# Adaptive layer norm, causal attention and gated channel mixing, per batch

A Trainium2 kernel in raw Bass, and a series of changes to it. Each change is traced through the code, then its result is given.

Each batch of 512 tokens by 256 channels is normalised, modulated, projected to queries, keys and values, put through causal attention with its row maximum subtracted, and then through a gated channel mix. `slots` runs a prologue, then two halves per batch (one per group of eight heads), a `Fori` loop that covers two batches a trip, and an epilogue. Each half `n` walks 22 positions: it computes scores and exponentials of `n`, prepares the next batch in `pre_step` and finishes the batch before in `post_step`. PE writes banks `PA` and `PB`, the score, maximum and value banks; ACT and DVE empty them, Pool masks `PT` and adds the last residual, and SP issues all transfers but the output store, which Pool issues. Only semaphore counts order the engines against each other: constant counts in the set-up, and counts tied to the batch or half index after it.

## The inputs

The reference program's inputs, by name, type and shape:

~~~text
L0_attn_query: float32 [16, 512, 256]
L0_attn_key: float32 [4, 512, 256]
L0_attn_value: float32 [4, 512, 256]
L0_attn_in_proj_weight: float32 [768, 256]
L0_attn_out_proj_weight: float32 [256, 256]
L0_ffn_W_r: float32 [256, 256]
L0_ffn_W_k: float32 [256, 256]
L0_ffn_W_v: float32 [256, 256]
L0_ffn_mu_r: float32 [256]
L0_ffn_mu_k: float32 [256]
L0_c: float32 [16, 256]
L0_wmod: float32 [256, 1536]
~~~

## The kernel

This version passes the check below.

~~~python
import concourse.bass as bass
from concourse import mybir
from contextlib import ExitStack
def adaln_attention_channel_mix_kernel(nc, x, qk_w, v_w, o_w, r_w, k_w, c_w, mu_r, mu_k, cond, mod_w, out):
    f32, bf16, i32 = mybir.dt.float32, mybir.dt.bfloat16, mybir.dt.int32
    ALU, ACT, AX = mybir.AluOpType, mybir.ActivationFunctionType, mybir.AxisListType
    B, T, E = x.shape
    P = 128
    TT = T // P
    EC = E // P
    H, D = 16, 16
    HS = P // D
    SL = H // HS
    HG = 4
    GS = HS // HG
    CT = 32
    NPC = 3
    KQ = 6 * D
    KS = KQ + 2
    RING = 4
    HT = sum(T - kb * P for kb in range(TT))
    SCALE = 1.0 / D ** 0.5
    EPS = 1e-5
    RSQRT_SEED = float(0x5f3759df)
    NEWTON = 3
    STATS_STEPS = 4 + 3 * NEWTON
    NEG = -1e30
    UM = 11
    UE = 10
    KBO = [0, T, 2 * T, T + 384]
    QR, KR = [(0, 3, 0), (3, 2, 0), (5, 1, 0)], [(0, 0), (1, 0), (2, 0), (3, 1), (4, 1), (5, 2)]
    NPOS = GS * UM
    PV_BEFORE, PV_THIS = 2, 14
    MAX_ENDS, MAXT_AT = 15, 16
    STATS1_AT, NORM1_AT, XNT_AT = 1, 2, (4, 5)
    QK_AT = (6, 2)
    HEADT_AT, ATTNT_AT, OUT_AT, NORM2_AT = (3, 5, 7, 9), (11, 13), (15, 17), 19
    XN2T_AT, DIFF_AT, MIX_AT, KEY_AT, REC_AT, VAL_AT = (1, 3), 4, (6, 7), (9, 11), (13, 15), (18, 20)
    def max_units(k):
        return range(min(NPOS, NPOS * k // MAX_ENDS), min(NPOS, NPOS * (k + 1) // MAX_ENDS))
    gate_dram = nc.dram_tensor("gate_rows", [B, 2 * E], f32, kind="Internal").ap()
    modc_dram = nc.dram_tensor("mod_columns", [B, P, 8], f32, kind="Internal").ap()
    q_dram = nc.dram_tensor("q_pieces", [RING, NPC, P, T], bf16, kind="Internal").ap()
    k_dram = nc.dram_tensor("k_pieces", [RING, NPC, P, T], bf16, kind="Internal").ap()
    m_dram = nc.dram_tensor("max_pieces", [RING, 2, HS, T], bf16, kind="Internal").ap()
    ctx = ExitStack()
    with ctx:
        def sb(name, shape, dt=f32):
            return ctx.enter_context(nc.sbuf_tensor(name, shape, dt))
        def sem(name):
            return ctx.enter_context(nc.semaphore(name))
        qk_sb = sb("qk_sb", [P, EC, 2 * E])
        v_sb = sb("v_sb", [P, EC, E])
        o_sb = sb("o_sb", [P, EC, E])
        r_sb = sb("r_sb", [P, EC, E])
        k_sb = sb("k_sb", [P, EC, E])
        c_sb = sb("c_sb", [P, EC, E])
        og_sb = sb("og_sb", [P, EC, E])
        cg_sb = sb("cg_sb", [P, EC, E])
        mu_sb = sb("mu_sb", [P, 2, EC])
        gate_sb = sb("gate_sb", [P, 2 * E])
        mpre = sb("mpre", [P, 8])
        mpost = sb("mpost", [P, 8])
        ident = sb("ident", [P, P])
        identb = sb("identb", [P, P], bf16)
        nidentb = sb("nidentb", [P, P], bf16)
        maskb = sb("maskb", [P, P], bf16)
        xin = sb("xin", [P, TT, E])
        st1 = sb("st1", [P, TT, 6])
        mv1 = sb("mv1", [P, TT, 2])
        nwt = sb("nwt", [P, 4, TT])
        rs1 = sb("rs1", [P, TT])
        nm1 = sb("nm1", [P, TT])
        hT = sb("hT", [P, EC, T])
        qsp = sb("qsp", [P, NPC, T], bf16)
        ksp = sb("ksp", [P, NPC, T], bf16)
        Qs = [sb(f"Qs{r}", [KS, HS, T], bf16) for r in range(RING)]
        Ks = [sb(f"Ks{r}", [KS, HS, T], bf16) for r in range(RING)]
        Va = [sb(f"Va{r}", [P, TT, HS, CT]) for r in range(RING)]
        rmax = sb("rmax", [P, TT, HS])
        mT = sb("mT", [HS, 2, T], bf16)
        PT = [sb(f"PT{g}", [P, HG, HT]) for g in range(GS)]
        oT = sb("oT", [P, SL * GS, T])
        pool_mark = sb("pool_mark", [P, 1])
        rec = sb("rec", [P, H])
        attn = sb("attn", [P, TT, E])
        aT = sb("aT", [P, EC, T])
        x1 = sb("x1", [P, TT, E])
        st2 = sb("st2", [P, TT, 6])
        mv2 = sb("mv2", [P, TT, 2])
        rs2 = sb("rs2", [P, TT])
        nm2 = sb("nm2", [P, TT])
        h2 = sb("h2", [P, EC, T + 1])
        xr = sb("xr", [P, EC, T])
        xk = sb("xk", [P, EC, T])
        ka = sb("ka", [P, EC, T])
        y = sb("y", [P, TT, E])
        mod_sb = sb_view(PT[0], P, EC, 6 * E)
        cond_sb = y[:, 0, 0:EC * B].rearrange("p (c b) -> p c b", c=EC)
        th_sb = y[:, 1, 0:EC * B].rearrange("p (c b) -> p c b", c=EC)
        sT = y[:, 2, 0:EC * B].rearrange("p (c b) -> p c b", c=EC)
        gr = [xr[0:B, 0, :], xr[0:B, 1, :], xk[0:B, 0, :], xk[0:B, 1, :]]
        modc = ka[:, 0, 0:B * 8].rearrange("p (b k) -> p b k", k=8)
        def bank(name):
            return ctx.enter_context(nc.psum_tensor(name, [P, 512], f32))
        ES = [bank(f"scores{i}") for i in range(2)]
        MX = [bank(f"maxed{i}") for i in range(2)]
        OT = [bank(f"pv{i}") for i in range(2)]
        PA = bank("pre_bank")
        PB = bank("post_bank")
        weights_loaded = sem("weights_loaded")
        cond_loaded = sem("cond_loaded")
        zeros_ready = sem("zeros_ready")
        ident_ready = sem("ident_ready")
        const_ready = sem("const_ready")
        bf_ready = sem("bf_ready")
        th_ready = sem("th_ready")
        silu_ready = sem("silu_ready")
        modc_full = sem("modc_full")
        modc_ready = sem("modc_ready")
        gate_full = sem("gate_full")
        gate_step = sem("gate_step")
        gate_ready = sem("gate_ready")
        mod_stored = sem("mod_stored")
        x_loaded = sem("x_loaded")
        mpre_loaded = sem("mpre_loaded")
        stats1_step = sem("stats1_step")
        rstd1_ready = sem("rstd1_ready")
        xn1_ready = sem("xn1_ready")
        xnT_full = sem("xnT_full")
        hT_done = sem("hT_done")
        q_full = sem("q_full")
        q_piece = sem("q_piece")
        k_full = sem("k_full")
        k_piece = sem("k_piece")
        v_full = sem("v_full")
        v_done = sem("v_done")
        q_stored = sem("q_stored")
        k_stored = sem("k_stored")
        stack_loaded = sem("stack_loaded")
        max_full = sem("max_full")
        max_read = sem("max_read")
        mT_full = sem("mT_full")
        m1_ready = sem("m1_ready")
        m2_ready = sem("m2_ready")
        m_stored = sem("m_stored")
        m_loaded = sem("m_loaded")
        sc_full = sem("sc_full")
        exp_done = sem("exp_done")
        masked = sem("masked")
        pv_full = sem("pv_full")
        oT_done = sem("oT_done")
        post_loaded = sem("post_loaded")
        gates_folded = sem("gates_folded")
        oTT_full = sem("oTT_full")
        rec_ready = sem("rec_ready")
        attn_done = sem("attn_done")
        aT_full = sem("aT_full")
        aT_done = sem("aT_done")
        o_full = sem("o_full")
        x1_done = sem("x1_done")
        stats2_step = sem("stats2_step")
        rstd2_ready = sem("rstd2_ready")
        xn2_ready = sem("xn2_ready")
        xn2T_full = sem("xn2T_full")
        h2_done = sem("h2_done")
        diff_done = sem("diff_done")
        mixed = sem("mixed")
        kp_full = sem("kp_full")
        relu_done = sem("relu_done")
        act_done = sem("act_done")
        rp_full = sem("rp_full")
        tanh_done = sem("tanh_done")
        vp_full = sem("vp_full")
        y_done = sem("y_done")
        out_added = sem("out_added")
        out_stored = sem("out_stored")
        block = ctx.enter_context(nc.Block())
        def later(count):
            return not isinstance(count, int) or count > 0
        def slots(e, prologue, half, epilogue):
            prologue()
            for i in range(SL):
                half(0, 0, i, True, False)
            with e.Fori(0, (B - 2) // 2) as pair:
                for k in range(2):
                    for i in range(SL):
                        half(2 * pair + 1 + k, (1 + k) % 2, i, False, False)
            for i in range(SL):
                half(B - 1, (B - 1) % 2, i, False, True)
            epilogue()
        def ring(par, i):
            return SL * par + i
        @block.sync
        def _(sp):
            sp.dma_start(xin[:, :, :], x[0].rearrange("(t p) e -> p t e", p=P)).then_inc(x_loaded, 16)
            sp.dma_start(cond_sb, cond.rearrange("(c p) b -> p c b", p=P)).then_inc(cond_loaded, 16)
            sp.dma_start(mod_sb, mod_w.rearrange("(c p) f -> p c f", p=P)).then_inc(cond_loaded, 16)
            for dst, src in ((qk_sb, qk_w), (v_sb, v_w), (o_sb, o_w), (r_sb, r_w), (k_sb, k_w), (c_sb, c_w)):
                sp.dma_start(dst[:, :, :], src.rearrange("(c p) f -> p c f", p=P)).then_inc(weights_loaded, 16)
            sp.dma_start(mu_sb[:, 0, :], mu_r).then_inc(weights_loaded, 16)
            sp.dma_start(mu_sb[:, 1, :], mu_k).then_inc(weights_loaded, 16)
            sp.wait_ge(modc_ready, 2)
            sp.dma_start(modc_dram.rearrange("b p k -> p b k"), modc).then_inc(mod_stored, 16)
            sp.wait_ge(gate_ready, 1)
            sp.dma_start(gate_dram, gr[3]).then_inc(mod_stored, 16)
            sp.wait_ge(mod_stored, 32)
            def load_mpre(b):
                if later(EC * b):
                    sp.wait_ge(hT_done, EC * b)
                sp.dma_start(mpre[:, :], modc_dram[b]).then_inc(mpre_loaded, 16)
            def load_x(b):
                if later(EC * b):
                    sp.wait_ge(xnT_full, EC * b)
                sp.dma_start(xin[:, :, :], x[b].rearrange("(t p) e -> p t e", p=P)).then_inc(x_loaded, 16)
                load_mpre(b)
            def stack(n, r):
                sp.wait_ge(q_piece, NPC * (n + 1))
                sp.dma_start(q_dram[r].rearrange("a p q -> p a q"), qsp[:, :, :]).then_inc(q_stored, 16)
                sp.wait_ge(k_piece, NPC * (n + 1))
                sp.dma_start(k_dram[r].rearrange("a p q -> p a q"), ksp[:, :, :]).then_inc(k_stored, 16)
                sp.wait_ge(q_stored, 16 * (n + 1))
                for j, cnt, a in QR:
                    src = q_dram[r, a:a + cnt].rearrange("a (d h) q -> (a d) (h q)", h=HS)
                    sp.dma_start(Qs[r][D * j:D * (j + cnt), :, :].rearrange("p h q -> p (h q)"), src)\
                      .then_inc(stack_loaded, 16)
                sp.wait_ge(k_stored, 16 * (n + 1))
                for j, a in KR:
                    src = k_dram[r, a].rearrange("(d h) q -> d (h q)", h=HS)
                    sp.dma_start(Ks[r][D * j:D * (j + 1), :, :].rearrange("p h q -> p (h q)"), src)\
                      .then_inc(stack_loaded, 16)
            def max_rows(n, r):
                sp.wait_ge(m2_ready, n + 1)
                sp.dma_start(m_dram[r].rearrange("a h q -> h a q"), mT[:, :, :]).then_inc(m_stored, 16)
                sp.wait_ge(m_stored, 16 * (n + 1))
                sp.dma_start(Qs[r][KQ:KS, :, :].rearrange("p h q -> p (h q)"),
                             m_dram[r].rearrange("a h q -> a (h q)")).then_inc(m_loaded, 16)
            def post_loads(b):
                if later(b):
                    sp.wait_ge(out_added, b)
                sp.dma_start(gate_sb[:, :], bcast_rows(gate_dram, b, P)).then_inc(post_loaded, 16)
                sp.dma_start(mpost[:, :], modc_dram[b]).then_inc(post_loaded, 16)
                sp.dma_start(x1[:, :, :], x[b].rearrange("(t p) e -> p t e", p=P)).then_inc(post_loaded, 16)
            def prologue():
                load_mpre(0)
                stack(0, 0)
                sp.wait_ge(stack_loaded, 16 * (len(QR) + len(KR)))
                stack(1, 1)
                max_rows(0, 0)
            def half(b, par, i, first, last):
                n = SL * b + i
                if i == 0:
                    if not last:
                        load_x(b + 1)
                    if not first:
                        post_loads(b - 1)
                if not last:
                    stack(n + 2, ring(1 - par, i))
                if i == 0:
                    max_rows(n + 1, ring(par, 1))
                elif not last:
                    max_rows(n + 1, ring(1 - par, 0))
            def epilogue():
                post_loads(B - 1)
            slots(sp, prologue, half, epilogue)
            sp.wait_ge(out_stored, 16 * B)
        @block.tensor
        def _(pe):
            mm = nc.tensor.matmul
            pe.wait_ge(cond_loaded, 32)
            pe.wait_ge(silu_ready, 1)
            for k, blk in enumerate((0, 1, 3, 4)):
                for co in range(EC):
                    for c in range(EC):
                        last = mm(PA[:, (EC * k + co) * B:(EC * k + co + 1) * B],
                                  mod_sb[:, c, blk * E + co * P:blk * E + (co + 1) * P], sT[:, c, :],
                                  start=(c == 0), stop=(c == EC - 1))
            last.then_inc(modc_full, 1)
            for k, blk in enumerate((2, 5)):
                for c in range(EC):
                    last = mm(PB[0:B, k * E:(k + 1) * E], sT[:, c, :], mod_sb[:, c, blk * E:(blk + 1) * E],
                              start=(c == 0), stop=(c == EC - 1))
            last.then_inc(gate_full, 1)
            pe.wait_ge(modc_ready, 2)
            pe.wait_ge(gate_step, 1)
            pe.wait_ge(weights_loaded, 16 * 8)
            pe.wait_ge(const_ready, 1)
            pe.wait_ge(bf_ready, 1)
            def xn_transpose(b, c):
                if c == 0:
                    pe.wait_ge(xn1_ready, b + 1)
                    if later(SL * b - 1):
                        pe.wait_ge(m2_ready, SL * b - 1)
                else:
                    pe.wait_ge(hT_done, EC * b + c)
                for t in range(TT):
                    last = nc.tensor.transpose(PA[:, t * P:(t + 1) * P], xin[:, t, c * P:(c + 1) * P], ident[:, :])
                last.then_inc(xnT_full, 1)
            def project_piece(b, i, which, j):
                n = SL * b + i
                full, piece, sp_tile = (q_full, q_piece, qsp) if which == 0 else (k_full, k_piece, ksp)
                if j == 0:
                    if which == 1:
                        pe.wait_ge(q_piece, NPC * (n + 1))
                    elif i == 0:
                        pe.wait_ge(hT_done, EC * (b + 1))
                    else:
                        if later(n):
                            pe.wait_ge(v_done, n)
                        if later(n - 1):
                            pe.wait_ge(m2_ready, n - 1)
                    for c in range(EC):
                        last = mm(PA[:, :], qk_sb[:, c, which * E + i * P:which * E + (i + 1) * P], hT[:, c, :],
                                  start=(c == 0), stop=(c == EC - 1))
                else:
                    pe.wait_ge(piece, NPC * n + j)
                    last = mm(PA[:, :], nidentb[:, :], sp_tile[:, j - 1, :], start=False, stop=True,
                              skip_group_check=True)
                last.then_inc(full, 1)
            def project_v(n, i):
                pe.wait_ge(k_piece, NPC * (n + 1))
                for t in range(TT):
                    for c in range(EC):
                        last = mm(PA[:, t * P:(t + 1) * P], hT[:, c, t * P:(t + 1) * P],
                                  v_sb[:, c, i * P:(i + 1) * P], start=(c == 0), stop=(c == EC - 1))
                last.then_inc(v_full, 1)
            def max_unit(n, r, u):
                if u == 0:
                    pe.wait_ge(stack_loaded, 16 * (len(QR) + len(KR)) * (n + 1))
                if later(GS * UM * n + u - 1):
                    pe.wait_ge(max_read, GS * UM * n + u - 1)
                bankt = MX[u % 2]
                h0, nh, qb = max_parts(u)
                w = (qb + 1) * P
                for k in range(nh):
                    mm(bankt[:, k * w:(k + 1) * w], Qs[r][0:KQ, h0 + k, qb * P:(qb + 1) * P],
                       Ks[r][0:KQ, h0 + k, 0:w], start=(k == 0), stop=False, skip_group_check=True)
                for k in range(nh):
                    last = mm(bankt[:, (k + 1) * w - P:(k + 1) * w], identb[:, :], maskb[:, :],
                              start=False, stop=(k == nh - 1), skip_group_check=True)
                last.then_inc(max_full, 1)
            def max_transpose(n):
                pe.wait_ge(max_read, GS * UM * (n + 1))
                pe.wait_ge(v_done, min(n + 2, SL * B) if isinstance(n, int) else n + 2)
                for qb in range(TT):
                    last = nc.tensor.transpose(PA[0:HS, qb * P:(qb + 1) * P], rmax[:, qb, :], ident[:, :])
                last.then_inc(mT_full, 1)
            def score_unit(n, r, u):
                if u == 0:
                    pe.wait_ge(m_loaded, 16 * (n + 1))
                if later(GS * UE * n + u - 1):
                    pe.wait_ge(exp_done, GS * UE * n + u - 1)
                at = 0
                for h, kb in score_parts(u):
                    w = T - kb * P
                    last = mm(ES[u % 2][:, at:at + w], Ks[r][:, h, kb * P:(kb + 1) * P], Qs[r][:, h, kb * P:T],
                              start=True, stop=True)
                    at += w
                last.then_inc(sc_full, 1)
            def pv(n, r, g):
                pe.wait_ge(v_done, n + 1)
                if later(GS * n + g - 1):
                    pe.wait_ge(oT_done, GS * n + g - 1)
                for kb in range(TT):
                    pe.wait_ge(masked, TT * (GS * n + g) + kb + 1)
                    w = T - kb * P
                    for h in range(HG):
                        last = mm(OT[g][CT * h:CT * (h + 1), kb * P:T], Va[r][:, kb, HG * g + h, :],
                                  PT[g][:, h, KBO[kb]:KBO[kb] + w], start=(kb == 0), stop=(kb == TT - 1))
                last.then_inc(pv_full, 1)
            def head_transpose(b, t):
                if t == 0:
                    pe.wait_ge(oT_done, SL * GS * (b + 1))
                    if later(2 * b):
                        pe.wait_ge(y_done, 2 * b)
                else:
                    pe.wait_ge(attn_done, TT * b + t)
                for g in range(SL * GS):
                    last = nc.tensor.transpose(PB[:, g * P:(g + 1) * P], oT[:, g, t * P:(t + 1) * P], ident[:, :])
                last.then_inc(oTT_full, 1)
            def attn_transpose(b, c):
                if c == 0:
                    pe.wait_ge(attn_done, TT * (b + 1))
                else:
                    pe.wait_ge(aT_done, EC * b + c)
                for t in range(TT):
                    last = nc.tensor.transpose(PB[:, t * P:(t + 1) * P], attn[:, t, c * P:(c + 1) * P], ident[:, :])
                last.then_inc(aT_full, 1)
            def token_product(actT, w, j):
                for t in (2 * j, 2 * j + 1):
                    for c in range(EC):
                        last = mm(PB[:, (t % 2) * E:(t % 2 + 1) * E], actT[:, c, t * P:(t + 1) * P], w[:, c, :],
                                  start=(c == 0), stop=(c == EC - 1))
                return last
            def out_project(b, j):
                if j == 0:
                    pe.wait_ge(aT_done, EC * (b + 1))
                    pe.wait_ge(gates_folded, 2 * b + 1)
                else:
                    pe.wait_ge(x1_done, 2 * b + j)
                token_product(aT, og_sb, j).then_inc(o_full, 1)
            def xn2_transpose(b, c):
                if c == 0:
                    pe.wait_ge(xn2_ready, b + 1)
                else:
                    pe.wait_ge(h2_done, EC * b + c)
                for t in range(TT):
                    last = nc.tensor.transpose(PB[:, t * P:(t + 1) * P], attn[:, t, c * P:(c + 1) * P], ident[:, :])
                last.then_inc(xn2T_full, 1)
            def key_project(b, co):
                if co == 0:
                    pe.wait_ge(mixed, 2 * b + 1)
                else:
                    pe.wait_ge(relu_done, EC * b + co)
                for c in range(EC):
                    last = mm(PB[:, :], k_sb[:, c, co * P:(co + 1) * P], xk[:, c, :],
                              start=(c == 0), stop=(c == EC - 1))
                last.then_inc(kp_full, 1)
            def receptance_project(b, j):
                if j == 0:
                    pe.wait_ge(mixed, 2 * b + 2)
                    pe.wait_ge(relu_done, EC * (b + 1))
                else:
                    pe.wait_ge(tanh_done, 2 * b + j)
                token_product(xr, r_sb, j).then_inc(rp_full, 1)
            def value_project(b, j):
                if j == 0:
                    pe.wait_ge(tanh_done, 2 * (b + 1))
                    pe.wait_ge(act_done, EC * (b + 1))
                    pe.wait_ge(gates_folded, 2 * b + 2)
                else:
                    pe.wait_ge(y_done, 2 * b + j)
                token_product(ka, cg_sb, j).then_inc(vp_full, 1)
            def pre_step(b, i, k):
                k0 = QK_AT[i]
                if i == 0 and k in XNT_AT:
                    xn_transpose(b, XNT_AT.index(k))
                if k0 <= k < k0 + 3:
                    project_piece(b, i, 0, k - k0)
                elif k0 + 3 <= k < k0 + 6:
                    project_piece(b, i, 1, k - k0 - 3)
                elif k == k0 + 6:
                    project_v(SL * b + i, i)
            def post_step(b, i, k):
                if i == 0:
                    if k in HEADT_AT:
                        head_transpose(b, HEADT_AT.index(k))
                    elif k in ATTNT_AT:
                        attn_transpose(b, ATTNT_AT.index(k))
                    elif k in OUT_AT:
                        out_project(b, OUT_AT.index(k))
                else:
                    if k in XN2T_AT:
                        xn2_transpose(b, XN2T_AT.index(k))
                    elif k in KEY_AT:
                        key_project(b, KEY_AT.index(k))
                    elif k in REC_AT:
                        receptance_project(b, REC_AT.index(k))
                    elif k in VAL_AT:
                        value_project(b, VAL_AT.index(k))
            def prologue():
                for i in range(SL):
                    for k in range(NPOS):
                        pre_step(0, i, k)
                for u in range(GS * UM):
                    max_unit(0, 0, u)
                max_transpose(0)
            def half(b, par, i, first, last):
                n = SL * b + i
                r, rn = ring(par, i), ring(par, 1) if i == 0 else ring(1 - par, 0)
                for k in range(NPOS):
                    g, u = divmod(k, UM)
                    if i == 0 or not last:
                        for m in max_units(k):
                            max_unit(n + 1, rn, m)
                    if u < UE:
                        score_unit(n, r, UE * g + u)
                    if k == PV_BEFORE and not (first and i == 0):
                        pv(n - 1, (r - 1) % RING, 1)
                    if k == PV_THIS:
                        pv(n, r, 0)
                    if not last:
                        pre_step(b + 1, i, k)
                    if k == MAXT_AT and (i == 0 or not last):
                        max_transpose(n + 1)
                    if not first:
                        post_step(b - 1, i, k)
            def epilogue():
                pv(SL * B - 1, RING - 1, 1)
                for i in range(SL):
                    for k in range(NPOS):
                        post_step(B - 1, i, k)
            slots(pe, prologue, half, epilogue)
        @block.scalar
        def _(act):
            fn = nc.scalar.activation
            act.wait_ge(cond_loaded, 32)
            fn(th_sb, cond_sb, ACT.Tanh, scale=0.5).then_inc(th_ready, 1)
            def norm1(b):
                act.wait_ge(rstd1_ready, b + 1)
                for t in range(TT):
                    last = fn(xin[:, t, :], xin[:, t, :], ACT.Identity, bias=nm1[:, t:t + 1], scale=rs1[:, t:t + 1])
                last.then_inc(xn1_ready, 1)
            def modulate1(b, c):
                act.wait_ge(xnT_full, EC * b + c + 1)
                act.wait_ge(mpre_loaded, 16 * (b + 1))
                if c == 0:
                    if later(SL * b):
                        act.wait_ge(v_full, SL * b)
                fn(hT[:, c, :], PA[:, :], ACT.Identity, bias=mpre[:, c:c + 1], scale=mpre[:, EC + c:EC + c + 1])\
                    .then_inc(hT_done, 1)
            def piece(n, which, j):
                full, done, tile, stored = ((q_full, q_piece, qsp, q_stored) if which == 0 else
                                            (k_full, k_piece, ksp, k_stored))
                act.wait_ge(full, NPC * n + j + 1)
                if j == 0:
                    if later(16 * n):
                        act.wait_ge(stored, 16 * n)
                fn(tile[:, j, :], PA[:, :], ACT.Copy).then_inc(done, 1)
            def max_piece(n):
                act.wait_ge(mT_full, n + 1)
                if later(16 * n):
                    act.wait_ge(m_stored, 16 * n)
                fn(mT[:, 0, :], PA[0:HS, :], ACT.Copy, scale=-1.0).then_inc(m1_ready, 1)
            def exp_unit(n, u):
                g, v = divmod(u, UE)
                act.wait_ge(sc_full, GS * UE * n + u + 1)
                if v == 0:
                    if later(GS * n + g - 1):
                        act.wait_ge(pv_full, GS * n + g - 1)
                pair, w = divmod(v, 5)
                if w < 4:
                    h, part = 2 * pair + w // 2, w % 2
                    fn(PT[g][:, h, part * T:(part + 1) * T], ES[u % 2][:, :], ACT.Exp, scale=SCALE)\
                        .then_inc(exp_done, 1)
                else:
                    fn(PT[g][:, 2 * pair:2 * pair + 2, 2 * T:HT], ES[u % 2][:, :].rearrange("p (h q) -> p h q", h=2),
                       ACT.Exp, scale=SCALE).then_inc(exp_done, 1)
            def take_pv(n, b, i, g):
                act.wait_ge(pv_full, GS * n + g + 1)
                if later(TT * b):
                    act.wait_ge(oTT_full, TT * b)
                fn(oT[:, GS * i + g, :], OT[g][:, :], ACT.Copy).then_inc(oT_done, 1)
            def take_attn(b, c):
                act.wait_ge(aT_full, EC * b + c + 1)
                fn(aT[:, c, :], PB[:, :], ACT.Copy).then_inc(aT_done, 1)
            def norm2(b):
                act.wait_ge(rstd2_ready, b + 1)
                for t in range(TT):
                    last = fn(attn[:, t, :], x1[:, t, :], ACT.Identity, bias=nm2[:, t:t + 1], scale=rs2[:, t:t + 1])
                last.then_inc(xn2_ready, 1)
            def modulate2(b, c):
                act.wait_ge(xn2T_full, EC * b + c + 1)
                if later(2 * b):
                    act.wait_ge(mixed, 2 * b)
                fn(h2[:, c, 1:T + 1], PB[:, :], ACT.Identity, bias=mpost[:, 4 + c:5 + c],
                   scale=mpost[:, 6 + c:7 + c]).then_inc(h2_done, 1)
            def relu(b, c):
                act.wait_ge(kp_full, EC * b + c + 1)
                if later(2 * b):
                    act.wait_ge(vp_full, 2 * b)
                fn(ka[:, c, :], PB[:, :], ACT.Relu).then_inc(relu_done, 1)
            def receptance(b, j):
                act.wait_ge(rp_full, 2 * b + j + 1)
                if later(16 * b):
                    act.wait_ge(out_stored, 16 * b)
                fn(y[:, 2 * j:2 * j + 2, :], PB[:, :].rearrange("p (t e) -> p t e", t=2), ACT.Tanh, scale=0.5)\
                    .then_inc(tanh_done, 1)
            def pre_step(b, i, k):
                k0 = QK_AT[i]
                if i == 0 and k == NORM1_AT:
                    norm1(b)
                if i == 0 and k in XNT_AT:
                    modulate1(b, XNT_AT.index(k))
                if k in (k0, k0 + 2):
                    piece(SL * b + i, 0, k - k0)
                elif k in (k0 + 3, k0 + 5):
                    piece(SL * b + i, 1, k - k0 - 3)
            def post_step(b, i, k):
                if i == 0:
                    if k in ATTNT_AT:
                        take_attn(b, ATTNT_AT.index(k))
                    elif k == NORM2_AT:
                        norm2(b)
                else:
                    if k in XN2T_AT:
                        modulate2(b, XN2T_AT.index(k))
                    elif k in KEY_AT:
                        relu(b, KEY_AT.index(k))
                    elif k in REC_AT:
                        receptance(b, REC_AT.index(k))
            def prologue():
                for i in range(SL):
                    for k in range(NPOS):
                        pre_step(0, i, k)
                max_piece(0)
            def half(b, par, i, first, last):
                n = SL * b + i
                for k in range(NPOS):
                    g, u = divmod(k, UM)
                    if u < UE:
                        exp_unit(n, UE * g + u)
                    if k == PV_BEFORE and not (first and i == 0):
                        if i == 0:
                            take_pv(n - 1, b - 1, 1, 1)
                        else:
                            take_pv(n - 1, b, 0, 1)
                    if k == PV_THIS:
                        take_pv(n, b, i, 0)
                    if not last:
                        pre_step(b + 1, i, k)
                    if k == MAXT_AT and (i == 0 or not last):
                        max_piece(n + 1)
                    if not first:
                        post_step(b - 1, i, k)
            def epilogue():
                take_pv(SL * B - 1, B - 1, 1, 1)
                for i in range(SL):
                    for k in range(NPOS):
                        post_step(B - 1, i, k)
            slots(act, prologue, half, epilogue)
        @block.vector
        def _(dve):
            v = nc.vector
            v.memset(h2[:, :, 0:1], 0.0)
            for r in range(RING):
                v.memset(Va[r][:, :, :, D:CT], 1.0)
            for r in range(RING):
                last = v.memset(Ks[r][KQ:KS, :, :], 1.0)
            last.then_inc(bf_ready, 1)
            dve.wait_ge(th_ready, 1)
            v.scalar_tensor_tensor(out=sT, in0=th_sb, scalar=1.0, in1=cond_sb, op0=ALU.add, op1=ALU.mult)\
                .then_inc(silu_ready, 1)
            dve.wait_ge(modc_full, 1)
            for k in range(4):
                src = PA[:, EC * k * B:EC * (k + 1) * B].rearrange("p (c b) -> p b c", c=EC)
                last = v.tensor_scalar(modc[:, :, EC * k:EC * (k + 1)], src, 0.5, float(k % 2), ALU.mult, ALU.add)
                if k >= 2:
                    last.then_inc(modc_ready, 1)
            dve.wait_ge(gate_full, 1)
            v.tensor_scalar(gr[0], PB[0:B, :], 0.5, None, ALU.mult).then_inc(gate_step, 1)
            dve.wait_ge(gate_step, 1)
            v.tensor_scalar(gr[1], gr[0], -1.0, None, ALU.mult).then_inc(gate_step, 1)
            dve.wait_ge(gate_step, 2)
            v.scalar_tensor_tensor(out=gr[2], in0=gr[0], scalar=0.25, in1=gr[1], op0=ALU.max, op1=ALU.max)\
                .then_inc(gate_step, 1)
            dve.wait_ge(gate_step, 3)
            v.tensor_scalar(gr[1], gr[0], 0.0, 2.0, ALU.is_ge, ALU.mult).then_inc(gate_step, 1)
            dve.wait_ge(gate_step, 4)
            v.scalar_tensor_tensor(out=gr[3], in0=gr[1], scalar=-1.0, in1=gr[2], op0=ALU.add, op1=ALU.mult)\
                .then_inc(gate_step, 1)
            dve.wait_ge(gate_step, 5)
            v.tensor_scalar(gr[3][:, E:2 * E], gr[3][:, E:2 * E], 0.5, None, ALU.mult).then_inc(gate_ready, 1)
            def stats(b, src, st, mv, rs, nm, step, ready):
                done = [STATS_STEPS * b]
                def link(ins):
                    ins.then_inc(step, 1)
                    done[0] = done[0] + 1
                    dve.wait_ge(step, done[0])
                for t in range(TT):
                    last = v.bn_stats(st[:, t, :], src[:, t, :])
                link(last)
                v.memset(nwt[:, 3, :], 0.0)
                for t in range(TT):
                    last = v.bn_aggr(mv[:, t, :], st[:, t, :])
                link(last)
                ve, nv, yy, t2 = (nwt[:, k, :] for k in range(4))
                link(v.tensor_scalar(ve, mv[:, :, 1], EPS, None, ALU.add))
                v.tensor_scalar(nv, ve, -0.5, None, ALU.mult)
                link(v.tensor_scalar(rs[:, :].bitcast(i32), ve.bitcast(i32), -0.5, RSQRT_SEED, ALU.mult, ALU.add))
                for _ in range(NEWTON):
                    link(v.tensor_tensor(yy, rs[:, :], rs[:, :], ALU.mult))
                    link(v.tensor_tensor(t2, yy, nv, ALU.mult))
                    link(v.scalar_tensor_tensor(out=rs[:, :], in0=t2, scalar=1.5, in1=rs[:, :], op0=ALU.add,
                                                op1=ALU.mult))
                v.scalar_tensor_tensor(out=nm[:, :], in0=mv[:, :, 0], scalar=-1.0, in1=rs[:, :], op0=ALU.mult,
                                       op1=ALU.mult).then_inc(ready, 1)
            def stats1(b):
                dve.wait_ge(x_loaded, 16 * (b + 1))
                if later(b):
                    dve.wait_ge(xn1_ready, b)
                stats(b, xin, st1, mv1, rs1, nm1, stats1_step, rstd1_ready)
            def piece(n, which, j):
                full, done, tile = (q_full, q_piece, qsp) if which == 0 else (k_full, k_piece, ksp)
                dve.wait_ge(full, NPC * n + j + 1)
                v.tensor_copy(tile[:, j, :], PA[:, :]).then_inc(done, 1)
            def take_v(n, r):
                dve.wait_ge(v_full, n + 1)
                if later(GS * (n - RING + 1)):
                    dve.wait_ge(pv_full, GS * (n - RING + 1))
                v.tensor_copy(Va[r][:, :, :, 0:D], PA[:, :].rearrange("p (t h d) -> p t h d", t=TT, h=HS))\
                    .then_inc(v_done, 1)
            def max_unit(n, u):
                dve.wait_ge(max_full, GS * UM * n + u + 1)
                if u == 0:
                    if later(n):
                        dve.wait_ge(mT_full, n)
                h0, nh, qb = max_parts(u)
                w = (qb + 1) * P
                v.reduce_max(rmax[:, qb, h0:h0 + nh], MX[u % 2][:, 0:nh * w].rearrange("p (h k) -> p h k", h=nh),
                             axis=AX.X).then_inc(max_read, 1)
            def max_piece(n):
                dve.wait_ge(m1_ready, n + 1)
                dve.wait_ge(mT_full, n + 1)
                v.scalar_tensor_tensor(out=mT[:, 1, :], in0=PA[0:HS, :], scalar=-1.0, in1=mT[:, 0, :], op0=ALU.mult,
                                       op1=ALU.subtract).then_inc(m2_ready, 1)
            def normalise(b, t):
                dve.wait_ge(oTT_full, TT * b + t + 1)
                heads = PB[:, :].rearrange("p (h c) -> p h c", c=CT)
                v.reciprocal(rec[:, :], heads[:, :, D]).then_inc(rec_ready, 1)
                dve.wait_ge(rec_ready, TT * b + t + 1)
                if t == 0:
                    if later(EC * b):
                        dve.wait_ge(xn2T_full, EC * b)
                v.tensor_tensor(attn[:, t, :].rearrange("p (h d) -> p h d", d=D), heads[:, :, 0:D],
                                rec[:, :].unsqueeze(2).to_broadcast([P, H, D]), ALU.mult).then_inc(attn_done, 1)
            def add_attention(b, j):
                dve.wait_ge(o_full, 2 * b + j + 1)
                dve.wait_ge(post_loaded, 48 * (b + 1))
                v.tensor_tensor(x1[:, 2 * j:2 * j + 2, :], PB[:, :].rearrange("p (t e) -> p t e", t=2),
                                x1[:, 2 * j:2 * j + 2, :], ALU.add).then_inc(x1_done, 1)
            def stats2(b):
                dve.wait_ge(x1_done, 2 * (b + 1))
                if later(b):
                    dve.wait_ge(xn2_ready, b)
                stats(b, x1, st2, mv2, rs2, nm2, stats2_step, rstd2_ready)
            def mix(b, which, dst):
                dve.wait_ge(diff_done, b + 1)
                dve.wait_ge(rp_full, 2 * b)
                for c in range(EC):
                    last = v.scalar_tensor_tensor(out=dst[:, c, :], in0=aT[:, c, :], scalar=mu_sb[:, which, c:c + 1],
                                                  in1=h2[:, c, 0:T], op0=ALU.mult, op1=ALU.add)
                last.then_inc(mixed, 1)
            def gate_value(b, j):
                dve.wait_ge(vp_full, 2 * b + j + 1)
                dve.wait_ge(tanh_done, 2 * b + j + 1)
                yj = y[:, 2 * j:2 * j + 2, :]
                v.scalar_tensor_tensor(out=yj, in0=yj, scalar=1.0, in1=PB[:, :].rearrange("p (t e) -> p t e", t=2),
                                       op0=ALU.add, op1=ALU.mult).then_inc(y_done, 1)
            def pre_step(b, i, k, r):
                k0 = QK_AT[i]
                n = SL * b + i
                if i == 0 and k == STATS1_AT:
                    stats1(b)
                if k == k0 + 1:
                    piece(n, 0, 1)
                elif k == k0 + 4:
                    piece(n, 1, 1)
                elif k == k0 + 6:
                    take_v(n, r)
            def post_step(b, i, k):
                if i == 0:
                    if k in HEADT_AT:
                        normalise(b, HEADT_AT.index(k))
                    elif k in OUT_AT:
                        add_attention(b, OUT_AT.index(k))
                        if k == OUT_AT[-1]:
                            stats2(b)
                else:
                    if k == MIX_AT[0]:
                        mix(b, 1, xk)
                    elif k == MIX_AT[1]:
                        mix(b, 0, xr)
                    elif k in VAL_AT:
                        gate_value(b, VAL_AT.index(k))
            dve.wait_ge(weights_loaded, 16 * 8)
            def prologue():
                for i in range(SL):
                    for k in range(NPOS):
                        pre_step(0, i, k, i)
                for u in range(GS * UM):
                    max_unit(0, u)
                max_piece(0)
            def half(b, par, i, first, last):
                n = SL * b + i
                for k in range(NPOS):
                    if i == 0 or not last:
                        for m in max_units(k):
                            max_unit(n + 1, m)
                    if not last:
                        pre_step(b + 1, i, k, ring(1 - par, i))
                    if k == MAXT_AT and (i == 0 or not last):
                        max_piece(n + 1)
                    if not first:
                        post_step(b - 1, i, k)
            def epilogue():
                for i in range(SL):
                    for k in range(NPOS):
                        post_step(B - 1, i, k)
            slots(dve, prologue, half, epilogue)
        @block.gpsimd
        def _(pool):
            g_ = nc.gpsimd
            g_.memset(ident[:, :], 0.0)
            g_.memset(pool_mark[:, :], 0.0)
            g_.memset(maskb[:, :], 0.0).then_inc(zeros_ready, 1)
            pool.wait_ge(zeros_ready, 1)
            g_.affine_select(out=ident[:, :], in_=ident[:, :], compare_op=ALU.not_equal, fill=1.0, base=0,
                             pattern=[[-1, P]], channel_multiplier=1).then_inc(ident_ready, 1)
            g_.affine_select(out=maskb[:, :], in_=maskb[:, :], compare_op=ALU.is_ge, fill=NEG, base=0,
                             pattern=[[-1, P]], channel_multiplier=1)
            pool.wait_ge(ident_ready, 1)
            g_.tensor_copy(identb[:, :], ident[:, :])
            g_.tensor_scalar(nidentb[:, :], ident[:, :], -1.0, None, ALU.mult).then_inc(const_ready, 1)
            pool.wait_ge(weights_loaded, 16 * 8)
            def mask(n, g):
                pool.wait_ge(exp_done, UE * (GS * n + g + 1))
                g_.tensor_tensor(pool_mark[:, :], pool_mark[:, :], pool_mark[:, :], ALU.mult)
                for kb in range(TT):
                    blk = PT[g][:, :, KBO[kb]:KBO[kb] + P]
                    g_.affine_select(out=blk, in_=blk, compare_op=ALU.is_ge, fill=0.0, base=0,
                                     pattern=[[0, HG], [1, P]], channel_multiplier=-1).then_inc(masked, 1)
            def fold_gates(b):
                pool.wait_ge(post_loaded, 48 * (b + 1))
                if later(2 * b):
                    pool.wait_ge(o_full, 2 * b)
                ga = gate_sb[:, 0:E].unsqueeze(1).to_broadcast([P, EC, E])
                gb = gate_sb[:, E:2 * E].unsqueeze(1).to_broadcast([P, EC, E])
                g_.tensor_tensor(og_sb[:, :, :], o_sb[:, :, :], ga, ALU.mult).then_inc(gates_folded, 1)
                if later(2 * b):
                    pool.wait_ge(vp_full, 2 * b)
                g_.tensor_tensor(cg_sb[:, :, :], c_sb[:, :, :], gb, ALU.mult).then_inc(gates_folded, 1)
            def diff(b):
                pool.wait_ge(h2_done, EC * (b + 1))
                pool.wait_ge(o_full, 2 * (b + 1))
                g_.tensor_tensor(aT[:, :, :], h2[:, :, 1:T + 1], h2[:, :, 0:T], ALU.subtract)\
                    .then_inc(diff_done, 1)
            def square(b, c):
                pool.wait_ge(relu_done, EC * b + c + 1)
                g_.tensor_tensor(ka[:, c, :], ka[:, c, :], ka[:, c, :], ALU.mult).then_inc(act_done, 1)
            def finish(b):
                pool.wait_ge(y_done, 2 * (b + 1))
                g_.tensor_tensor(y[:, :, :], y[:, :, :], x1[:, :, :], ALU.add).then_inc(out_added, 1)
                pool.wait_ge(out_added, b + 1)
                pool.dma_start(out[b].rearrange("(t p) e -> p t e", p=P), y[:, :, :]).then_inc(out_stored, 16)
            def post_step(b, i, k):
                if i == 0:
                    if k == 4:
                        fold_gates(b)
                else:
                    if k == DIFF_AT:
                        diff(b)
                    elif k in KEY_AT:
                        square(b, KEY_AT.index(k))
                    elif k == VAL_AT[-1]:
                        finish(b)
            def prologue():
                pass
            def half(b, par, i, first, last):
                n = SL * b + i
                for k in range(NPOS):
                    if k == 10:
                        mask(n, 0)
                    if not first:
                        post_step(b - 1, i, k)
                    if k == 21:
                        mask(n, 1)
            def epilogue():
                for i in range(SL):
                    for k in range(NPOS):
                        post_step(B - 1, i, k)
            slots(pool, prologue, half, epilogue)
def sb_view(tile, P, a, n):
    flat = tile[:, :, :].rearrange("p a b -> p (a b)")
    return flat[:, 0:a * n].rearrange("p (a n) -> p a n", a=a)
def bcast_rows(dram, b, P):
    return dram[b].unsqueeze(0).to_broadcast([P, dram.shape[1]])
def max_parts(u):
    g, v = divmod(u, 11)
    if v < 8:
        return 4 * g + v // 2, 1, 3 - v % 2
    if v < 10:
        return 4 * g + 2 * (v - 8), 2, 1
    return 4 * g, 4, 0
def score_parts(u):
    pair, w = divmod(u, 5)
    if w < 4:
        h = 2 * pair + w // 2
        return [(h, 0)] if w % 2 == 0 else [(h, 1), (h, 3)]
    return [(2 * pair, 2), (2 * pair + 1, 2)]
def kernel(**inputs):
    import numpy as _np
    import concourse.bacc as _bacc
    from concourse import mybir as _mybir
    from concourse.bass_utils import run_bass_kernel_spmd as _run
    a = {k: _np.asarray(v) for k, v in inputs.items()}
    E, D, H = 256, 16, 16
    in_w = a["L0_attn_in_proj_weight"].T
    qk = in_w[:, 0:2 * E].reshape(E, 2, 2, H // 2, D).transpose(0, 1, 2, 4, 3).reshape(E, 2 * E)
    arrays = {
        "x": a["L0_attn_query"], "qk_w": qk, "v_w": in_w[:, 2 * E:3 * E], "o_w": a["L0_attn_out_proj_weight"].T,
        "r_w": a["L0_ffn_W_r"].T, "k_w": a["L0_ffn_W_k"].T, "c_w": a["L0_ffn_W_v"].T,
        "mu_r": a["L0_ffn_mu_r"].reshape(2, 128).T, "mu_k": a["L0_ffn_mu_k"].reshape(2, 128).T,
        "cond": a["L0_c"].T, "mod_w": a["L0_wmod"],
    }
    arrays = {k: _np.ascontiguousarray(v) for k, v in arrays.items()}
    nc = _bacc.Bacc("TRN2", target_bir_lowering=False, num_devices=1)
    args = [nc.dram_tensor(k, v.shape, _mybir.dt.from_np(v.dtype), kind="ExternalInput").ap()
            for k, v in arrays.items()]
    out = nc.dram_tensor("out", a["L0_attn_query"].shape, _mybir.dt.float32, kind="ExternalOutput").ap()
    adaln_attention_channel_mix_kernel(nc, *args, out)
    r = _run(nc, [arrays], core_ids=[0])
    return r.results[0]["out"]
~~~

## The check

Each version is built for the chip and then run in the instruction-level simulator with its race detector on. The run must end, and the outputs must be finite and agree with the reference within bounds. A version can fail by a data race (a PSUM bank conflict among them), a semaphore race, a deadlock, NaN or inf, wrong values, a read of memory that it has not written, or a refusal by the build. The simulator fills memory that was never written with NaN and refuses most reads of bytes that still belong to an earlier tile.

## Change 1, to the kernel above

~~~diff
--- before.py
+++ after.py
@@ -30,11 +30,13 @@
     KBO = [0, T, 2 * T, T + 384]
     QR, KR = [(0, 3, 0), (3, 2, 0), (5, 1, 0)], [(0, 0), (1, 0), (2, 0), (3, 1), (4, 1), (5, 2)]
     NPOS = GS * UM
-    PV_BEFORE, PV_THIS = 2, 14
-    MAX_ENDS, MAXT_AT = 15, 16
-    STATS1_AT, NORM1_AT, XNT_AT = 1, 2, (4, 5)
-    QK_AT = (6, 2)
-    HEADT_AT, ATTNT_AT, OUT_AT, NORM2_AT = (3, 5, 7, 9), (11, 13), (15, 17), 19
+    PV_BEFORE, PV_THIS = 2, 13
+    MAX_ENDS, MAXT_AT = 15, 17
+    STATS1_AT, NORM1_AT, XNT_AT = 0, 2, (4, 5)
+    Q_AT = ((6, 8, 9), (2, 4, 6))
+    K_AT = ((11, 13, 14), (8, 10, 12))
+    V_AT = (15, 14)
+    HEADT_AT, ATTNT_AT, OUT_AT, NORM2_AT = (3, 5, 7, 8), (10, 12), (14, 16), 20
     XN2T_AT, DIFF_AT, MIX_AT, KEY_AT, REC_AT, VAL_AT = (1, 3), 4, (6, 7), (9, 11), (13, 15), (18, 20)
     def max_units(k):
         return range(min(NPOS, NPOS * k // MAX_ENDS), min(NPOS, NPOS * (k + 1) // MAX_ENDS))
@@ -432,14 +434,13 @@
                     pe.wait_ge(y_done, 2 * b + j)
                 token_product(ka, cg_sb, j).then_inc(vp_full, 1)
             def pre_step(b, i, k):
-                k0 = QK_AT[i]
                 if i == 0 and k in XNT_AT:
                     xn_transpose(b, XNT_AT.index(k))
-                if k0 <= k < k0 + 3:
-                    project_piece(b, i, 0, k - k0)
-                elif k0 + 3 <= k < k0 + 6:
-                    project_piece(b, i, 1, k - k0 - 3)
-                elif k == k0 + 6:
+                elif k in Q_AT[i]:
+                    project_piece(b, i, 0, Q_AT[i].index(k))
+                elif k in K_AT[i]:
+                    project_piece(b, i, 1, K_AT[i].index(k))
+                elif k == V_AT[i]:
                     project_v(SL * b + i, i)
             def post_step(b, i, k):
                 if i == 0:
@@ -567,15 +568,14 @@
                 fn(y[:, 2 * j:2 * j + 2, :], PB[:, :].rearrange("p (t e) -> p t e", t=2), ACT.Tanh, scale=0.5)\
                     .then_inc(tanh_done, 1)
             def pre_step(b, i, k):
-                k0 = QK_AT[i]
                 if i == 0 and k == NORM1_AT:
                     norm1(b)
-                if i == 0 and k in XNT_AT:
+                elif i == 0 and k in XNT_AT:
                     modulate1(b, XNT_AT.index(k))
-                if k in (k0, k0 + 2):
-                    piece(SL * b + i, 0, k - k0)
-                elif k in (k0 + 3, k0 + 5):
-                    piece(SL * b + i, 1, k - k0 - 3)
+                elif k in Q_AT[i] and k != Q_AT[i][1]:
+                    piece(SL * b + i, 0, Q_AT[i].index(k))
+                elif k in K_AT[i] and k != K_AT[i][1]:
+                    piece(SL * b + i, 1, K_AT[i].index(k))
             def post_step(b, i, k):
                 if i == 0:
                     if k in ATTNT_AT:
@@ -738,15 +738,14 @@
                 v.scalar_tensor_tensor(out=yj, in0=yj, scalar=1.0, in1=PB[:, :].rearrange("p (t e) -> p t e", t=2),
                                        op0=ALU.add, op1=ALU.mult).then_inc(y_done, 1)
             def pre_step(b, i, k, r):
-                k0 = QK_AT[i]
                 n = SL * b + i
                 if i == 0 and k == STATS1_AT:
                     stats1(b)
-                if k == k0 + 1:
+                if k == Q_AT[i][1]:
                     piece(n, 0, 1)
-                elif k == k0 + 4:
+                elif k == K_AT[i][1]:
                     piece(n, 1, 1)
-                elif k == k0 + 6:
+                elif k == V_AT[i]:
                     take_v(n, r)
             def post_step(b, i, k):
                 if i == 0:
@@ -842,7 +841,7 @@
                         diff(b)
                     elif k in KEY_AT:
                         square(b, KEY_AT.index(k))
-                    elif k == VAL_AT[-1]:
+                    elif k == NPOS - 1:
                         finish(b)
             def prologue():
                 pass
~~~

The change gives the projection pieces explicit position tables in place of `QK_AT`, shifts several other schedule positions, and moves `finish` to position `NPOS - 1`. Two things are to be checked: whether every handover of bank `PA` among `project_piece`, `project_v` and `max_transpose` is still covered by a wait in matching order on each engine, and whether `finish` ahead of `mask(n, 1)` on Pool closes no cycle of waits.

In half `n`, PE writes `PA` at 4, 5 (`xn_transpose`), 6, 8, 9, 11, 13, 14, 15 and 17 for `i == 0`, and at 2, 4, 6, 8, 10, 12, 14 and 17 for `i == 1`. ACT and DVE test the same tables: ACT takes the transposes and pieces 0 and 2, DVE takes piece 1 and `take_v`. The first write waits for `m2_ready` at n + 1, which follows both reads of `max_piece(n)`. Later ones wait for `hT_done`, for `NPC * n + j` copies (with the piece's own `n`), for three query copies, for three key copies, and `max_transpose(n + 1)` waits for `v_done` n + 3, the `take_v` of this half. Every overwrite stands behind its reader, in one order on all engines.

`finish(b - 1)` waits for `y_done` 2b, raised by `gate_value` at position 20 of `half(b, 1)`. Up to there PE needs masks only for `pv(n - 1, ..., 1)` at 2 and `pv(n, r, 0)` at 13. Pool issues those masks in the half before and at position 10. `mask(n, 1)` serves `pv(n, ..., 1)` in the next half, so `finish` waits for nothing behind it.

Verdict: it passes the check.

Result: the version passed the check.

## Change 2, on top of change 1

~~~diff
--- before.py
+++ after.py
@@ -31,13 +31,13 @@
     QR, KR = [(0, 3, 0), (3, 2, 0), (5, 1, 0)], [(0, 0), (1, 0), (2, 0), (3, 1), (4, 1), (5, 2)]
     NPOS = GS * UM
     PV_BEFORE, PV_THIS = 2, 13
-    MAX_ENDS, MAXT_AT = 15, 17
+    MAX_ENDS, MAXT_AT = 15, 16
     STATS1_AT, NORM1_AT, XNT_AT = 0, 2, (4, 5)
     Q_AT = ((6, 8, 9), (2, 4, 6))
     K_AT = ((11, 13, 14), (8, 10, 12))
     V_AT = (15, 14)
-    HEADT_AT, ATTNT_AT, OUT_AT, NORM2_AT = (3, 5, 7, 8), (10, 12), (14, 16), 20
-    XN2T_AT, DIFF_AT, MIX_AT, KEY_AT, REC_AT, VAL_AT = (1, 3), 4, (6, 7), (9, 11), (13, 15), (18, 20)
+    HEADT_AT, ATTNT_AT, OUT_AT = (3, 5, 7, 8), (10, 12), (14, 16)
+    NORM2_AT, XN2T_AT, DIFF_AT, MIX_AT, KEY_AT, REC_AT, VAL_AT = 1, (3, 5), 6, (8, 9), (11, 13), (15, 17), (19, 21)
     def max_units(k):
         return range(min(NPOS, NPOS * k // MAX_ENDS), min(NPOS, NPOS * (k + 1) // MAX_ENDS))
     gate_dram = nc.dram_tensor("gate_rows", [B, 2 * E], f32, kind="Internal").ap()
@@ -184,12 +184,13 @@
             prologue()
             for i in range(SL):
                 half(0, 0, i, True, False)
-            with e.Fori(0, (B - 2) // 2) as pair:
+            with e.Fori(0, (B - 3) // 2) as pair:
                 for k in range(2):
                     for i in range(SL):
                         half(2 * pair + 1 + k, (1 + k) % 2, i, False, False)
-            for i in range(SL):
-                half(B - 1, (B - 1) % 2, i, False, True)
+            for b in range(B - 3, B):
+                for i in range(SL):
+                    half(b, b % 2, i, False, b == B - 1)
             epilogue()
         def ring(par, i):
             return SL * par + i
@@ -248,20 +249,20 @@
                 stack(0, 0)
                 sp.wait_ge(stack_loaded, 16 * (len(QR) + len(KR)))
                 stack(1, 1)
+                load_x(1)
                 max_rows(0, 0)
             def half(b, par, i, first, last):
                 n = SL * b + i
-                if i == 0:
-                    if not last:
-                        load_x(b + 1)
-                    if not first:
-                        post_loads(b - 1)
+                if i == 0 and not first:
+                    post_loads(b - 1)
                 if not last:
                     stack(n + 2, ring(1 - par, i))
                 if i == 0:
                     max_rows(n + 1, ring(par, 1))
                 elif not last:
                     max_rows(n + 1, ring(1 - par, 0))
+                if i == 0 and (not isinstance(b, int) or b + 2 < B):
+                    load_x(b + 2)
             def epilogue():
                 post_loads(B - 1)
             slots(sp, prologue, half, epilogue)
@@ -580,10 +581,10 @@
                 if i == 0:
                     if k in ATTNT_AT:
                         take_attn(b, ATTNT_AT.index(k))
-                    elif k == NORM2_AT:
+                else:
+                    if k == NORM2_AT:
                         norm2(b)
-                else:
-                    if k in XN2T_AT:
+                    elif k in XN2T_AT:
                         modulate2(b, XN2T_AT.index(k))
                     elif k in KEY_AT:
                         relu(b, KEY_AT.index(k))
@@ -841,7 +842,7 @@
                         diff(b)
                     elif k in KEY_AT:
                         square(b, KEY_AT.index(k))
-                    elif k == NPOS - 1:
+                    elif k == VAL_AT[-1]:
                         finish(b)
             def prologue():
                 pass
~~~

The change issues `load_x` a batch earlier, peels the last three batches from the loop, moves `norm2` into the second half, and retimes later steps. Two things are to be checked: whether `load_x(b + 2)` overwrites `xin` and `mpre` only after batch `b + 1` has been read from them, and whether the new `slots` bounds run each batch exactly once with the right `par`.

`load_x(b + 2)` waits for `xnT_full` 2(b + 2) before it writes `xin`. That count needs both transposes of batch b + 1, which wait for `xn1_ready` b + 2, hence for the in-place `norm1` and for `stats1` before it. `load_mpre(b + 2)` waits for `hT_done` 2(b + 2), raised after both `modulate1` reads of `mpre`. PE reaches those transposes at positions 4 and 5 of `half(b, 0)`, so these waits of SP can be met from there on, and both buffers have then been read.

The version it starts from gives each batch once only for even B. The loop now runs (B - 4) / 2 trips, batches 1 to B - 4, and the tail runs B - 3, B - 2 and B - 1. `b % 2` equals the `(1 + k) % 2` of the loop. Loads are `load_x(1)` in the prologue, 2 in batch 0, 3 to B - 2 in the loop and B - 1 in batch B - 3: each once.

`norm2` at position 1 of the second half follows `stats2` at 16 of the first and precedes `xn2_transpose` at 3.

Verdict: it passes the check.

Result: the version passed the check.

## Change 3, on top of change 1

~~~diff
--- before.py
+++ after.py
@@ -850,10 +850,10 @@
                 for k in range(NPOS):
                     if k == 10:
                         mask(n, 0)
+                    if k == NPOS - 1:
+                        mask(n, 1)
                     if not first:
                         post_step(b - 1, i, k)
-                    if k == 21:
-                        mask(n, 1)
             def epilogue():
                 for i in range(SL):
                     for k in range(NPOS):
~~~

The change places `mask(n, 1)` before `post_step` at position `NPOS - 1` on Pool, so that it precedes `finish`. Two things are to be checked: whether the `exp_done` count awaited by `mask(n, 1)` can be reached without anything that the later `finish` supplies, and whether the waits on `out_added` and `out_stored` still order `post_loads` and `receptance` after `finish` has used `x1` and `y`.

`mask(n, 1)` waits for `exp_done` 20n + 20, and the last of these comes from ACT at position 20. In `half(b, 1)` the later `finish(b - 1)` supplies `out_added` b and `out_stored` 16b. Before position 20, `receptance(b - 1, j)` at 13 and 15 asks for `out_stored` 16(b - 1). SP must pass `post_loads(b - 1)`, which asks for `out_added` b - 1, to issue `max_rows(n, ...)` for the scores. Both counts end with `finish(b - 2)`, one batch earlier on Pool. PE's value products wait for `y_done`, `tanh_done`, `act_done` and `gates_folded`, none of which `finish` raises. The mask is released without it.

`finish(b - 1)` reads `y` and `x1` in one `tensor_tensor` that raises `out_added` to b. `post_loads(b)` waits for exactly b before it rewrites `x1`. The store of `y` waits for that same count and raises `out_stored` to 16b, which `receptance(b, j)` awaits before it writes `y`. Both rewrites sit in `half(b + 1, ...)` or the epilogue, after `finish` in the schedule, and both counts name the matching batch.

Verdict: it passes the check.

Result: the version passed the check.

## Change 4, to the kernel above

~~~diff
--- before.py
+++ after.py
@@ -842,7 +842,7 @@
                         diff(b)
                     elif k in KEY_AT:
                         square(b, KEY_AT.index(k))
-                    elif k == VAL_AT[-1]:
+                    elif k == NPOS - 1:
                         finish(b)
             def prologue():
                 pass
@@ -851,10 +851,10 @@
                 for k in range(NPOS):
                     if k == 10:
                         mask(n, 0)
+                    if k == NPOS - 1:
+                        mask(n, 1)
                     if not first:
                         post_step(b - 1, i, k)
-                    if k == 21:
-                        mask(n, 1)
             def epilogue():
                 for i in range(SL):
                     for k in range(NPOS):
~~~

The change moves `finish` from `VAL_AT[-1]` to position `NPOS - 1` and puts `mask(n, 1)` ahead of `post_step` there. Two things are to be checked: whether no engine needs `out_added` or `out_stored` from `finish` before `exp_done` can release `mask(n, 1)`, and whether `pv(n, r, 1)` still reads `PT[1]` only after the matching `masked` increments.

In `half(b, 1)` the delayed `finish(b - 1)` raises `out_added` to b and `out_stored` to 16b. On the other engines the first users of these counts are `post_loads(b)` on SP and `receptance(b, j)` on ACT, both in halves of batch b + 1 or in the epilogue. `mask(n, 1)` waits for `exp_done` 20n + 20, raised by ACT at position 20 of the present half. On the way there ACT asks for `out_stored` 16(b - 1) and SP for `out_added` b - 1, which `finish(b - 2)` supplied a batch earlier. No wait leads from the exponentials back to the delayed `finish`.

Pool issues `mask(n, 0)` at 10 and `mask(n, 1)` at 21 in every half, each adding 4 to `masked`. Before `mask(n, 1)` the count is therefore 8n + 4. `pv(n, r, 1)`, at position 2 of the next half or in the epilogue, waits for `TT * (GS * n + g) + kb + 1`, which is 8n + 5 to 8n + 8, so block `kb` is read after its own `affine_select`. ACT overwrites `PT[1]` at position 11 of half n + 1 only after `pv_full` 2n + 2, which counts that `pv`.

Verdict: it passes the check.

Result: the version passed the check.

## Change 5, to the kernel above

~~~diff
--- before.py
+++ after.py
@@ -186,8 +186,9 @@
                 for k in range(2):
                     for i in range(SL):
                         half(2 * pair + 1 + k, (1 + k) % 2, i, False, False)
-            for i in range(SL):
-                half(B - 1, (B - 1) % 2, i, False, True)
+            for b in range(B - 3, B):
+                for i in range(SL):
+                    half(b, b % 2, i, False, b == B - 1)
             epilogue()
         def ring(par, i):
             return SL * par + i
@@ -246,6 +247,7 @@
                 stack(0, 0)
                 sp.wait_ge(stack_loaded, 16 * (len(QR) + len(KR)))
                 stack(1, 1)
+                load_x(1)
                 max_rows(0, 0)
             def half(b, par, i, first, last):
                 n = SL * b + i
~~~

The change runs the last three batches as peeled halves after the unchanged `Fori` loop and adds a `load_x(1)` to the sync prologue. Two things are to be checked: whether `slots` runs each batch exactly once, so that semaphore counts match their batch indices, and whether each batch is loaded into `xin` and `mpre` once, so that `x_loaded` and `mpre_loaded` count the right load.

`Fori(0, (B - 2) // 2)` runs two batches a trip from batch 1. The kernel above, with batches 0 and B - 1 around it, gives each batch once only for even B, so the loop ends at B - 2. The new tail starts at `B - 3`, and batches B - 3 and B - 2 run twice with counts already used. That fault lies behind the loop; SP meets another one before it.

`load_x(1)` in the prologue waits for `xnT_full` 2 and starts a transfer of `x[1]` into `xin` that takes `x_loaded` from 16 to 32. After `max_rows(0, 0)`, `half(0, 0, 0, True, False)` calls `load_x(b + 1)` with b = 0: the same transfer behind the same wait.

`xnT_full` 2 leads back through `xn1_ready` 1 and `rstd1_ready` 1 to `x_loaded` 16 only. The Trainium skill's DMA page says that an earlier transfer on a queue need not have finished writing when a later one completes, so the two writes of `xin` race. A chip suffers too: `x_loaded` reaches 48 with `x[1]`, the count `stats1(2)` takes for batch 2.

Verdict: it fails with a data race.

Result: the version failed with a data race.

~~~text
RaceCondition: Single-core race (core 0)
WRITE(xin) without proper synchronization with prior op WRITE(xin) that updates x_loaded to 32, but this WRITE only waited on x_loaded >= 16. Both are SDMA packets (numbered per (queue, engine) ring, over the whole run, in the order their producers registered them): prior is packets on HWDGE queue of SP (qSPDynamicHW) engines 0,1,2,3,4,5,6,7,8,9,10,11,12,13,14,15 (#36 on engine 0); current is packets on HWDGE queue of SP (qSPDynamicHW) engines 0,1,2,3,4,5,6,7,8,9,10,11,12,13,14,15 (#40 on engine 0): same ring (engine 0), but no packet from #36 up to (not including) #40 carries DMB or WB, and a [cut]
[cut]
~~~

## Change 6, on top of change 4

~~~diff
--- before.py
+++ after.py
@@ -851,10 +851,10 @@
                 for k in range(NPOS):
                     if k == 10:
                         mask(n, 0)
-                    if k == NPOS - 1:
-                        mask(n, 1)
                     if not first:
                         post_step(b - 1, i, k)
+                    if k == 21:
+                        mask(n, 1)
             def epilogue():
                 for i in range(SL):
                     for k in range(NPOS):
~~~

The change returns `mask(n, 1)` to after `post_step` on Pool, while `finish` stays at position `NPOS - 1`, so `finish` now precedes it. Two things are to be checked: whether the `y_done` count awaited by `finish` can be reached without the `masked` increments of the `mask(n, 1)` behind it, and whether `post_loads` and `receptance` rewrite `x1` and `y` only after `finish` has used them.

`finish(b - 1)` waits for `y_done` 2b, raised by `gate_value(b - 1, 1)` at DVE position 20 of `half(b, 1)`, after `value_project(b - 1, 1)` at PE position 20. Until then PE uses `masked` twice: `pv(n - 1, ..., 1)` at 2 needs counts up to 8n, from the previous half's masks, and `pv(n, r, 0)` at 14 needs up to 8n + 4, from `mask(n, 0)` at Pool position 10. ACT's wait for `pv_full` at position 11 is for 2n, which `pv(n - 1, ..., 1)` completes. The increments of `mask(n, 1)` serve `pv(n, ..., 1)` at position 2 of the next half, behind `value_project(b - 1, 1)` on PE. `finish` is released without them.

`out_added` rises to b when the `tensor_tensor` that reads `y` and `x1` completes, and `post_loads(b)` waits for b before its transfer into `x1`. The store of `y` is issued after that same count and takes `out_stored` to 16b. `receptance(b, j)` waits for 16b before it writes `y`, so both rewrites follow the use.

Verdict: it passes the check.

Result: the version passed the check.
